# A change to a kernel

A Trainium2 kernel in raw Bass. Each change is traced through the code before it is run; then its result is given, and at the end why.

## The inputs

From the reference program:

~~~python
kernel_name = 'mk_decoder_preln_d1_seqx_r8_1b7959'
~~~

The reference program's inputs, by name, type and shape:

~~~text
x: float32 [128, 64, 128]
ctx_1024: float32 [128, 64, 128]
L0_attn_wq: float32 [128, 128]
L0_attn_bq: float32 [128]
L0_attn_wk: float32 [128, 128]
L0_attn_bk: float32 [128]
L0_attn_wv: float32 [128, 128]
L0_attn_bv: float32 [128]
L0_attn_wo: float32 [128, 128]
L0_attn_bo: float32 [128]
L0_xattn_Wq: float32 [128, 128]
L0_xattn_bq: float32 [128]
L0_xattn_Wk: float32 [128, 128]
L0_xattn_bk: float32 [128]
L0_xattn_Wv: float32 [128, 128]
L0_xattn_bv: float32 [128]
L0_xattn_Wo: float32 [128, 128]
L0_xattn_bo: float32 [128]
L0_ffn_norm_scale: float32 [128]
L0_ffn_w_router: float32 [8, 128]
L0_ffn_w_up: float32 [8, 512, 128]
L0_ffn_w_down: float32 [8, 128, 256]
~~~

## The kernel

This version passes the check below. Parts that the changes do not touch are left out, as marked.

~~~python
from contextlib import ExitStack
import math
import concourse.bass as bass
from concourse import mybir
F32, BF16 = mybir.dt.float32, mybir.dt.bfloat16
I32, U32 = mybir.dt.int32, mybir.dt.uint32
ALU = mybir.AluOpType
ACT = mybir.ActivationFunctionType
AX = mybir.AxisListType
P = 128
B, L, E, H = 128, 64, 128, 16
D = E // H
T = B * L
NT = T // P
GT = 4
NG = NT // GT
GW = GT * P
NE, HID, TOPK = 8, 256, 2
# ... lines 19 to 22 left out
XS = NXI // 2
# ... lines 24 to 29 left out
DEST, EXPERT, GATE, SLOPE, MEAN = E, E + 1, E + 3, E + 5, E + 6
# ... lines 31 to 48 left out
HALF = E // 2
def need(eng, sem, count):
    if not (isinstance(count, int) and count <= 0):
        eng.wait_ge(sem, count)
def bcast_rows(ap, rows, first, width):
    return bass.AP(ap.tensor, first, [[0, rows], [1, width]])
def build(nc, x, ctx_t, ctx_r, wqkv_p, b_all, wo, wq2, wk2, wv2t, wo2, bq2, bk2, bv2, scale, w_router, w_experts,
          tri, stri, ident, iota, dest, walk, place, late_in, out):
    with ExitStack() as ctx:
        def sb(name, shape, dt=F32):
            return ctx.enter_context(nc.sbuf_tensor(name, shape, dt))
# ... lines 60 to 67 left out
        wqkv = sb("wqkv", [P, 3 * E])
        wo_s, wq2_s, wk2_s, wv2t_s, wo2_s = (sb(n, [P, E]) for n in ("wo_s", "wq2_s", "wk2_s", "wv2t_s", "wo2_s"))
        bq2_s, bk2_s, bv2_s, scale_s = sb("bq2_s", [P, 1]), sb("bk2_s", [P, 1]), sb("bv2_s", [P, 1]), sb("scale_s", [P, 1])
        q_shift, wkk = sb("q_shift", [P, 3]), sb("wkk", [P, E + 1])
        wvo_s, bv2_wide = sb("wvo_s", [P, E]), sb("bv2_wide", [P, P])
        wr_s = sb("wr_s", [P, NE])
        w_s = sb("w_s", [P, NE * W_E])
        diag = w_s[:, 0:L * L].rearrange("p (t l) -> p t l", t=L)
        late = w_s[:, L * L:L * L + L // OCT * L].rearrange("p (t l) -> p t l", t=L // OCT)
        late_of = w_s[:, L * L + L // OCT * L:L * L + L // OCT * L + P]
        tri_s, stri_s, id_s = sb("tri_s", [P, P]), sb("stri_s", [P, P]), sb("id_s", [P, P])
        iota_s = sb("iota_s", [P, 162])
        row_of, tile_of_row, row_weight = (iota_s[:, 159 + j:160 + j] for j in range(3))
        iota2 = sb("iota2", [P, P, 2], BF16)
        tile2 = sb("tile2", [P, NT], BF16)
        walk_s = sb("walk_s", [P, (NTAB + 1) * NPAIR + 3])
        sums_of = walk_s[:, 0:NTAB * NPAIR].rearrange("p (m c) -> p m c", m=NTAB)
        pair_of = walk_s[:, NTAB * NPAIR:(NTAB + 1) * NPAIR]
        step_a, step_b, step_code = (walk_s[:, (NTAB + 1) * NPAIR + j:(NTAB + 1) * NPAIR + j + 1] for j in range(3))
# ... lines 87 to 91 left out
        ones3 = sb("ones3", [P, P], BF16)
# ... lines 93 to 95 left out
        vo_f, vo_r, vo_a, vo_b = (sb(f"vo_{n}", [3, E]) for n in ("f", "r", "a", "b"))
# ... lines 97 to 103 left out
        xh = sb("xh", [P, GT, E])
        xT = sb("xT", [P, GW])
        ex, rl = [sb(f"ex{i}", [P, 2 * E]) for i in range(2)], [sb(f"rl{i}", [P, 2 * E]) for i in range(2)]
        v8 = [sb(f"v8_{i}", [P, E]) for i in range(2)]
        qk = [sb(f"qk{i}", [P, GT, 2 * E]) for i in range(2)]
# ... lines 109 to 111 left out
        outer = [shared[:, i * D * E:(i + 1) * D * E] for i in range(GT)]
        R = sb("R", [P, (D + 1) * E])
        num = [sb(f"num{i}", [P, GT, E]) for i in range(2)]
        zq = sb("zq", [P, GT * E])
        den = sb("den", [P, GT * H])
        on = sb("on", [P, GT, E])
# ... lines 118 to 123 left out
        x2T, k2T = sb("x2T", [P, GW]), sb("k2T", [P, GW])
        ct = [sb(f"ct{i}", [P, GW]) for i in range(2)]
# ... lines 126 to 138 left out
        u_early = [qk[i // 2][:].rearrange("p t e -> p (t e)")[:, i % 2 * GW:(i % 2 + 1) * GW].rearrange("p (t e) -> p t e", t=GT)
# ... lines 140 to 149 left out
        cnt_m, sums = sb("cnt_m", [P, NTAB, NPAIR]), sb("sums", [P, NTAB])
# ... lines 151 to 194 left out
        LATE += 4 * P + 4 * E
        silu = [[shared[:, LATE + k * HID:LATE + (k + 1) * HID] for k in (2 * i, 2 * i + 1)] for i in range(2)]
        hid = [[sb(f"hid{i}_{k}", [P, HID]) for k in range(2)] for i in range(2)]
        w_tile = [[ct[i][:], u[i][:].rearrange("p t e -> p (t e)")] for i in range(2)]
        eq, gt = [sb(f"eq{i}", [P, 2, TOPK]) for i in range(2)], [sb(f"gt{i}", [P, 2]) for i in range(4)]
# ... lines 200 to 209 stand in the diff
        bias_ch = sem("bias_ch")
        setup, padded = sem("setup"), sem("padded")
        x_in = sems("x_in", 2)
        ct_in = sems("ct_in", 2)
        a_st, a_mv, a_ve, a_rs, a_xh = sem("a_st"), sem("a_mv"), sem("a_ve"), sem("a_rs"), sem("a_xh")
        a_ex = sem("a_ex")
        a_mr, a_nb, c_mr, c_nb = sem("a_mr"), sem("a_nb"), sem("c_mr"), sem("c_nb")
        a_tr, a_xT, a_proj, a_pev, a_f, a_outer = (sem(n) for n in ("a_tr", "a_xT", "a_proj", "a_pev", "a_f", "a_outer"))
        b_run, b_mul, b_red = sem("b_run"), sem("b_mul"), sem("b_red")
        b_keys, b_dots = sem("b_keys"), sem("b_dots")
        c_den, c_rden, c_on, c_tr, c_oT, c_y, c_x1, c_st, c_mv, c_ve, c_rs = (
            sem(n) for n in ("c_den", "c_rden", "c_on", "c_tr", "c_oT", "c_y", "c_x1", "c_st", "c_mv", "c_ve", "c_rs"))
        d_xh, d_tr, d_xT, d_k, d_kT, d_gram, d_gd = (
            sem(n) for n in ("d_xh", "d_tr", "d_xT", "d_k", "d_kT", "d_gram", "d_gd"))
        w_mean, w_ch, kk_ch, kk_mm, kk_w = (sem(n) for n in ("w_mean", "w_ch", "kk_ch", "kk_mm", "kk_w"))
# ... lines 225 to 228 left out
        fold_wide, fold_mm, fold_w, fold_ch = (sem(n) for n in ("fold_wide", "fold_mm", "fold_w", "fold_ch"))
# ... lines 230 to 248 left out
        b_o2 = bias3[:, E:2 * E]
        b_vo = vo3[:].unsqueeze(1).broadcast_to([P, GT, E])
        def settle(eng):
            eng.sem_inc(settled, 1)
        def grp(n, i=None):
            if i is None:
                return n, n % 2, n // 2
            return 2 * i + n, n % 2, i + n // 2
        FIRST, LAST = -2, NG + 1
        def slots(eng, slot):
            for n in range(FIRST, 4):
                slot(n, None)
            with eng.Fori(2, (NG - 2) // 2) as i:
                slot(0, i)
                slot(1, i)
            for n in range(NG - 2, LAST + 1):
                slot(n, None)
        def stage(n, i, shift):
            if i is None and not 0 <= n + shift < NG:
# ... lines 268 to 273 left out
        def cross_slots(slot):
            for n in range(-1, NG + 4):
                slot(n)
        def cross_stage(n, shift):
            return grp(n + shift) if 0 <= n + shift < NG else None
        def batches_at(slots, n):
            return [(b, GT * g, GT * ng) for b, (g, ng) in enumerate(BATCHES) if slots[b] == n]
        def expert_stage(n, i, shift):
            j, m = n + shift, NXI + n + shift
            if i is None:
                return (j, m - XS, m % NX, m // NX) if -XS <= j < NT else None
            return UNROLL * i + j, UNROLL * i + m - XS, m % NX, UNROLL // NX * i + m // NX
        def items_of(i, j):
            return (1,) if i is None and j == -XS else (0, 1)
        def new_pair(j):
            return [((2 * (j + XS) + h) % NX, (2 * (j + XS) + h) // NX) for h in range(2)]
        def expert_of(load, packs, n, i, shift, h):
            at = n if i is None else UNROLL * i + n
# ... lines 292 to 306 left out
        dyn = bass.ds
        block = ctx.enter_context(nc.Block())
        @block.sync
        def _(sp):
            def x_load(i):
                for k in range(2):
                    need(sp, x_in[k], i * 16)
                    sp.dma_start(X[:, bass.ds((2 * i + k) * GT, GT), :],
                                 x[:, bass.ds((2 * i + k) * GT, GT), :]).then_inc(x_in[k], 16)
            x_load(0)
            n_w = 0
            for dst, src in ((wqkv[:], wqkv_p), (id_s[:], ident), (b_wide, bcast_rows(b_all, P, 0, 3 * E)),
                             (bias_f, bcast_rows(b_all, 3, 3 * E, NBIAS))):
                sp.dma_start(dst, src).then_inc(const_in, 16)
            for dst, src in ((wo_s[:], wo), (wq2_s[:], wq2), (wk2_s[:], wk2), (wv2t_s[:], wv2t),
                             (wo2_s[:], wo2), (bq2_s[:], bq2), (bk2_s[:], bk2), (bv2_s[:], bv2), (scale_s[:], scale),
                             (wr_s[:], w_router), (tri_s[:], tri), (stri_s[:], stri),
                             (iota_s[:], iota), (dest_s[:], dest), (walk_s[:], walk), (place_s[:], place),
                             (late_of, late_in)):
                sp.dma_start(dst, src).then_inc(w_in, 16)
                n_w += 16
            assert n_w == N_W
            with sp.Fori(1, NG // 2) as i:
                x_load(i)
            for k in range(2):
                sp.dma_start(ct[k][:], ctx_t[:, k * GW:(k + 1) * GW]).then_inc(ct_in[k], 16)
            def gram_store(g, p, r):
                sp.wait_ge(d_gd, g + 1)
                settle(sp)
                need(sp, gram_out[p], 16 * r)
                sp.dma_start(bass.AP(gram_d.tensor, g * (GT * P * 2 * L), [[2 * L, P], [P * 2 * L, GT], [1, 2 * L]]),
                             gd[p][:].rearrange("p t a b -> p t (a b)")).then_inc(gram_out[p], 16)
            def gram_and_context(i):
                for k in range(2):
                    g, p, r = grp(k, i)
                    gram_store(g, p, r)
                    sp.wait_ge(d_k, g + 1)
                    sp.dma_start(ct[p][:], ctx_t[:, bass.ds((g + 2) * GW, GW)]).then_inc(ct_in[p], 16)
            def diagonals(first, last):
# ... lines 346 to 348 left out
                sp.dma_start(diag[a:a + n], bass.AP(gram_d.tensor, a * L * 2 * L, [[L * 2 * L, n], [2 * L + 1, L], [1, L]])
# ... lines 350 to 356 left out
            def ctx_load(g, p, r):
                sp.dma_start(ct[p][:], ctx_r[:, dyn(g * GW, GW)]).then_inc(ct_in[p], 16)
            for g in (NG - 2, NG - 1):
                if g == NG - 1:
                    sp.wait_ge(d_k, NG)
                    for early in range(2):
                        ctx_load(*grp(early))
                sp.wait_ge(d_gd, g + 1)
                for h in range(2 if g < NG - 1 else 1):
                    first_b = (g - DIAG_PARTS[-1][1]) * 2 * GT + h
                    sp.dma_start(bass.AP(gram_t.tensor, first_b * PITCH, [[2 * L, L], [2 * PITCH, GT], [1, 2 * L]]),
# ... lines 368 to 370 left out
            sp.dma_start(late, bass.AP(gram_t.tensor, 0, [[PITCH // OCT, P], [2 * L + 1, L // OCT], [1, L]])
# ... lines 372 to 375 left out
            def circ_load(g, p, r):
                for h in range(2 if g >= 2 else 1):
                    src = bass.AP(prob_d.tensor, g * (GT * 2 * 2 * L) + (h * 2 * L + 1), [[1, L], [2 * 2 * L, GT], [1, L]])
                    sp.dma_start(circ[p][h * L:(h + 1) * L, :, h * L:(h + 1) * L], src).then_inc(circ_in[p], 16)
            sp.wait_ge(mean_ch, MEAN_STEPS)
            sp.dma_start(bass.AP(prob_d.tensor, 0, [[2 * L, P], [1, 2 * L]]), prob2[:].rearrange("p a l -> p (a l)")
# ... lines 382 to 386 left out
            def row_store(g):
# ... lines 388 to 392 left out
                sp.dma_start(bass.AP(xs_d.tensor, t * P * ROW, [[ROW, P], [P * ROW, GT], [1, ROW]]),
                             xs[:, t:t + GT, :]).then_inc(xs_out, 16)
            for g in range(NG - 2):
# ... lines 396 to 400 left out
                if g in LOADED:
                    own = slice(LOADED.index(g) * W_E, (LOADED.index(g) + 1) * W_E)
# ... lines 403 to 405 left out
            for g in range(len(STORED), NG):
                row_store(g)
        @block.gpsimd
        def _(pool):
# ... lines 410 to 412 left out
            pool.memset(ones3[:], 1.0).then_inc(setup, 1)
# ... lines 414 to 429 left out
            def features(g, p, r, k):
# ... lines 431 to 435 left out
                nc.gpsimd.tensor_tensor(qk[p][:, k, :], ex[k % 2][:], rl[k % 2][:], ALU.add).then_inc(a_f, 1)
            def outer_product(g, p, r, k):
                t = GT * g + k
                pool.wait_ge(a_f, t + 1)
                pool.wait_ge(a_pev, 3 * t + 3)
                need(pool, b_run, t - GT + 1)
                kk = qk[p][:, k, E:2 * E].rearrange("p (h d) -> p h d", h=H)
                vv = v8[k % 2][:].rearrange("p (h e) -> p h e", h=H)
                nc.gpsimd.tensor_tensor(
                    outer[k].rearrange("p (h e d) -> p h e d", h=H, e=D), vv.unsqueeze(3).broadcast_to([P, H, D, D]),
                    kk.unsqueeze(2).broadcast_to([P, H, D, D]), ALU.mult).then_inc(a_outer, 1)
            def slot(n, i):
# ... lines 448 to 450 left out
                if i is None and n == -1:
# ... lines 452 to 476 left out
            def cross_slot(n):
                e = cross_stage(n, 0)
                if e:
                    g, p, r = e
                    own = slice(GT * g, GT * g + GT)
# ... lines 482 to 495 left out
            def gather(m):
# ... lines 497 to 503 left out
                nc.gpsimd.indirect_dma_start(xg[q], None, xs_d[:, :], bass.IndirectOffsetOnAxis(ap=rows, axis=0)
                                             ).then_inc(xg_in[q], 16)
            def write_rows(j):
                q = j % NX
                pool.wait_ge(x_y, XS + j + 1)
                settle(pool)
                nc.gpsimd.indirect_dma_start(
                    out[:, :], bass.IndirectOffsetOnAxis(ap=xg[(NXI + j) % NX][:, DEST:DEST + 1].bitcast(U32), axis=0),
                    yg[q], None).then_inc(yg_out[q], 16)
            pool.wait_ge(xs_out, 16 * NG)
            pool.wait_ge(r_idx, 1)
            settle(pool)
# ... lines 516 to 519 left out
            for j in range(NT):
                if j + AHEAD < NT:
                    gather(NXI + j + AHEAD)
                write_rows(j)
            for q in range(NX):
# ... lines 525 to 542 stand in the diff
                act.wait_ge(b_dots, 2 * g + 2)
                nc.scalar.activation(den[:], den[:], ACT.Copy, bias=ATT_EPS).then_inc(c_den, 1)
            def negative_mean(g, p, mv, mv_sem, mr, mr_sem):
                act.wait_ge(mv_sem, GT * g + GT)
                nc.scalar.activation(mr[:], mv[p][:, :, 0], ACT.Copy, scale=-1.0).then_inc(mr_sem, 1)
            def norm(g, p, rs, rs_sem, mr, mr_sem, nb, nb_sem, dst, dst_sem, own=GT):
                act.wait_ge(rs_sem, g + 1)
                act.wait_ge(mr_sem, g + 1)
                for k in range(own):
                    nc.scalar.activation(nb[p][:, k:k + 1], mr[:, k:k + 1], ACT.Copy, bias=1.0, scale=rs[p][:, k:k + 1]).then_inc(nb_sem, 1)
                for k in range(own):
                    act.wait_ge(nb_sem, GT * g + k + 1)
                    nc.scalar.activation(dst[:, k, :], X[:, bass.ds(GT * g + k, 1), :].rearrange("p a b -> p (a b)"),
                                         ACT.Identity, bias=nb[p][:, k:k + 1], scale=rs[p][:, k:k + 1]).then_inc(dst_sem, 1)
            def slot(n, i):
# ... lines 558 to 564 stand in the diff
                if a1:
                    a_evac_xT(*a1)
                if d:
                    negative_mean(d[0], d[1], mv_c, c_mv, mr_c, c_mr)
                if a1:
                    a_evac_proj(*a1, 0)
                if c:
                    act.wait_ge(c_tr, c[0] + 1)
                    need(act, c_y, c[0])
                    nc.scalar.activation(oT[:], bank[5][:], ACT.Copy).then_inc(c_oT, 1)
                if a1:
                    a_evac_proj(*a1, 1)
                if d:
                    g, p, r = d
                    need(act, d_tr, g)
                    norm(g, p, rs_c, c_rs, mr_c, c_mr, nb_c, c_nb, xh2, d_xh, GT // 2 if i is None and g == NG - 1 else GT)
# ... lines 581 to 587 stand in the diff
                    a_evac_proj(*a1, 2)
                if b:
                    denominators(*b)
                if a0:
                    g, p, r = a0
                    need(act, a_tr, g)
                    negative_mean(g, p, mv_a, a_mv, mr_a, a_mr)
                    norm(g, p, rs_a, a_rs, mr_a, a_mr, nb_a, a_nb, xh, a_xh)
                if a1:
                    a_evac_proj(*a1, 3)
                if d:
# ... lines 599 to 601 left out
                    nc.scalar.activation(gd[p][:], bank[6][:, 0:GT * L].rearrange("p (t l) -> p t l", t=GT)
                                         .unsqueeze(2).broadcast_to([P, GT, 2, L]), ACT.Copy, scale=1.0 / E).then_inc(d_gd, 1)
            slots(act, slot)
            act.wait_ge(d_gd, NG)
            first_b = (NG - 1 - DIAG_PARTS[-1][1]) * 2 * GT + 1
            act.dma_start(bass.AP(gram_t.tensor, first_b * PITCH, [[2 * L, L], [2 * PITCH, GT], [1, 2 * L]]),
                          gd[(NG - 1) % 2][L:2 * L].rearrange("p t a b -> p t (a b)")).then_inc(gram_out[(NG - 1) % 2], 16)
            def copy_u(g):
# ... lines 610 to 612 left out
                nc.scalar.activation(u_of(g).rearrange("p t e -> p (t e)") if g < PRE - 2 else
                                     u[g % 2][:].rearrange("p t e -> p (t e)"), bank[g % 2][:], ACT.Copy).then_inc(e_u, 1)
# ... lines 615 to 617 left out
            nc.scalar.activation(prob[:], scores[:], ACT.Exp, bias=neg_max[:, 0:1]).then_inc(prob_e, 1)
# ... lines 619 to 622 left out
            for g in range(2):
                src = bass.AP(prob_d.tensor, g * (GT * 2 * 2 * L) + (2 * L + 1), [[1, L], [2 * 2 * L, GT], [1, L]])
                act.dma_start(circ[g][L:2 * L, :, L:2 * L], src).then_inc(circ_in[g], 16)
            copy_u(PRE - 1)
            def cross_slot(n):
# ... lines 628 to 630 left out
                if m and m[0] >= NG - 2:
                    rows_of(m[0])
                if f:
# ... lines 634 to 636 left out
                    nc.scalar.activation(xrT[:], bank[3][:], ACT.Copy).then_inc(f_xT, 1)
                if m and m[0] < NG - 2:
# ... lines 639 to 643 left out
                if n == NG + 2:
                    for g in range(NG - 2, NG):
                        clear(g)
            def rows_of(g):
                act.wait_ge(e_nb, g + 1)
                for t in range(GT * g, GT * g + GT):
                    nc.scalar.activation(xs[:, t, 0:E], X[:, t, :], ACT.Identity, bias=nb_e[:, t:t + 1],
                                         scale=rs_e[:, 0, t:t + 1]).then_inc(f_xr, 1)
            def clear(g):
# ... lines 653 to 655 left out
                nc.scalar.activation(X[:, GT * g:GT * g + GT, :].rearrange("p t e -> p (t e)"),
                                     zero[:, 0:1].broadcast_to([P, GW]), ACT.Copy).then_inc(cleared, 1)
            cross_slots(cross_slot)
            for b in range(NT // NSORT):
                act.wait_ge(o_tile, b + 1)
                need(act, o_mm, b - 1)
                nc.scalar.activation(is_row[b % 2][:, :, 0], is_tile[b % 2], ACT.Copy, scale=row_of).then_inc(o_part, 1)
            packs_act = [None, None]
            def expert_slot(n, i):
                xt, up, own = (expert_stage(n, i, k) for k in (2, 1, 0))
                if xt and (i is not None or xt[0] >= 0):
                    held = [expert_of(nc.scalar.value_load, packs_act, n, i, 2, h) for h in range(2)]
                if xt:
                    j, t, q, r = xt
                    p, new = n % 2, i is None and j < 0
                    act.wait_ge(x_tr, t + 1)
                    need(act, x_up, 2 * t - 2)
                    cols = slice(items_of(i, j)[0] * P if new else 0, (1 + new) * P)
                    nc.scalar.activation(xgT[p][:, cols], bank[0][:, cols], ACT.Copy, scale=scale_s[:, 0:1]).then_inc(x_xT, 1)
                if xt and (i is not None or xt[0] >= 0):
                    j, t, q, r = xt
                    act.wait_ge(x_up, 2 * t - 2)
                    nc.scalar.activation(w_tile[n % 2][0], w_s[:, dyn(held[0] * W_E, 2 * HID)], ACT.Copy).then_inc(x_wa, 1)
                for h in range(2):
# ... lines 680 to 685 left out
                    if h == 0 and xt and (i is not None or xt[0] >= 0):
                        nc.scalar.activation(w_tile[n % 2][1][:, 0:HID], w_s[:, dyn(held[1] * W_E, HID)], ACT.Copy).then_inc(x_wa, 1)
                if own and (i is not None or own[0] >= 0):
# ... lines 689 to 691 left out
                    nc.scalar.activation(xl[p], xg[q][:, 0:E], ACT.Identity, scale=xg[q][:, SLOPE:SLOPE + 1],
                                         bias=xg[q][:, MEAN:MEAN + 1]).then_inc(x_xl, 1)
            expert_slots(act, expert_slot)
        @block.vector
        def _(dve):
            def fold_projection():
# ... lines 698 to 701 left out
                nc.vector.scalar_tensor_tensor(wqkv[:], b_wide, 1.0 / E, wqkv[:], ALU.mult, ALU.add).then_inc(w_ch, 1)
            def fold_queries():
                nc.vector.tensor_reduce(q_shift[:, 0:1], wq2_s[:], AX.X, ALU.add).then_inc(kk_ch, 1)
# ... lines 705 to 709 left out
                nc.vector.tensor_scalar(wq2_s[:], wq2_s[:], q_shift[:, 2:3], None, ALU.add).then_inc(kk_ch, 1)
            def split_biases():
                n = 0
                def step(ins):
                    nonlocal n
                    n += 1
                    ins.then_inc(bias_ch, 1)
                    dve.wait_ge(bias_ch, n)
                step(nc.vector.tensor_copy(bias_p[0][:], bias_f))
                step(nc.vector.tensor_tensor(bias_r, bias_f, bias_p[0][:], ALU.subtract))
                step(nc.vector.tensor_copy(bias_p[1][:], bias_r))
                step(nc.vector.tensor_tensor(bias_a, bias_r, bias_p[1][:], ALU.subtract))
                step(nc.vector.tensor_copy(bias_p[2][:], bias_a))
                step(nc.vector.tensor_scalar(bias_b, bias_p[0][:], id_s[0:3, 0:1], None, ALU.mult))
                step(nc.vector.scalar_tensor_tensor(bias_r, bias_p[1][:], id_s[0:3, 1:2], bias_b, ALU.mult, ALU.add))
                dve.wait_ge(padded, 2)
                step(nc.vector.scalar_tensor_tensor(bias3[0:3, :], bias_p[2][:], id_s[0:3, 2:3], bias_r, ALU.mult, ALU.add))
            def stats(g, p, st, st_sem, mv, mv_sem, seen, per_group):
                need(dve, mv_sem, GT * g)
                settle(dve)
                for k in range(GT):
                    nc.vector.bn_stats(st[:, k, :], X[:, bass.ds(GT * g + k, 1), :].rearrange("p a b -> p (a b)")
                                       ).then_inc(st_sem, 1)
            def moments(g, p, st, st_sem, mv, mv_sem, seen, per_group):
                dve.wait_ge(st_sem, GT * g + GT)
                need(dve, seen, per_group * (g - 1))
                settle(dve)
# ... lines 737 to 744 left out
                    nc.vector.bn_aggr(mv_e[:, GT * g + k, :], st_e[:, k, :]).then_inc(e_mv, 1)
            def times_q(g, p, r, k):
                t = GT * g + k
                need(dve, b_red, t)
                dve.wait_ge(b_run, t + 1)
# ... lines 750 to 756 stand in the diff
                dve.wait_ge(b_mul, t + 1)
                if k == 0:
                    need(dve, c_on, g - 1)
                nc.vector.tensor_reduce(num[p][:, k, :], R[:, 0:D * E].rearrange("p (x d) -> p x d", d=D), AX.X, ALU.add
                                        ).then_inc(b_red, 1)
# ... lines 762 to 769 stand in the diff
                nc.vector.tensor_reduce(den[:], zq[:].rearrange("p (x d) -> p x d", d=D), AX.X, ALU.add).then_inc(b_dots, 1)
            def split_fold():
                dve.wait_ge(fold_mm, 1)
                n = 0
                def step(ins):
                    nonlocal n
# ... lines 776 to 782 stand in the diff
                step(nc.vector.tensor_tensor(vo_a[:], vo_r[:], vo_p[1][:], ALU.subtract))
                step(nc.vector.tensor_copy(vo_p[2][:], vo_a[:]))
                step(nc.vector.tensor_scalar(vo_b[:], vo_p[0][:], id_s[0:3, 0:1], None, ALU.mult))
                step(nc.vector.scalar_tensor_tensor(vo_r[:], vo_p[1][:], id_s[0:3, 1:2], vo_b[:], ALU.mult, ALU.add))
# ... lines 787 to 793 stand in the diff
                need(dve, c_tr, g)
                dve.wait_ge(b_red, GT * g + GT)
                nc.vector.tensor_tensor(
                    on[:].rearrange("p t (h d) -> p (t h) d", h=H), num[p][:].rearrange("p t (h d) -> p (t h) d", h=H),
                    rden.unsqueeze(2).broadcast_to([P, GT * H, D]), ALU.mult).then_inc(c_on, 1)
            def add_attention(g, p, r):
                dve.wait_ge(c_y, g + 1)
                dve.wait_ge(a_xh, GT * g + GT)
                xg = X[:, bass.ds(GT * g, GT), :]
                nc.vector.tensor_tensor(xg, xg, bank[6][:].rearrange("p (t e) -> p t e", t=GT), ALU.add
                                        ).then_inc(c_x1, 1)
            def slot(n, i):
# ... lines 806 to 816 stand in the diff
                    dve.wait_ge(x_in[p], 16 * r + 16)
                    stats(g, p, st_a, a_st, mv_a, a_mv, a_nb, GT)
                if b:
                    sum_heads(*b, 1)
# ... lines 821 to 823 left out
                if i is None and n == FIRST:
                    fold_projection()
                    split_biases()
                if i is None and n == -1:
                    dve.wait_ge(w_in, N_W)
                    nc.vector.tensor_copy(bv2_wide[:], bv2_s[:, 0:1].broadcast_to([P, P])).then_inc(fold_wide, 1)
                    fold_queries()
                if i is None and n == NG:
                    split_fold()
                if b:
                    times_q(*b, 2)
                if c:
                    add_attention(*c)
                if b:
                    sum_heads(*b, 2)
                if c:
                    dve.wait_ge(c_x1, c[0] + 1)
                    stats(c[0], c[1], st_c, c_st, mv_c, c_mv, c_nb, GT)
                if b:
                    times_q(*b, 3)
# ... lines 844 to 850 stand in the diff
            nc.vector.tensor_copy(xs[:, :, DEST:DEST + 1].bitcast(U32), dest_s[:].unsqueeze(2)).then_inc(s_gate, 1)
            nc.vector.tensor_scalar(wr_s[:], wr_s[:], scale_s[:, 0:1], None, ALU.mult).then_inc(setup, 1)
            nc.vector.tensor_copy(stri_b[:], stri_s[:]).then_inc(setup, 1)
            nc.vector.tensor_scalar(select[:, 0:NT], iota_s[:, 0:NT], tile_of_row, row_weight, ALU.is_equal, ALU.mult).then_inc(setup, 1)
# ... lines 855 to 861 left out
            def last_rows(g, p):
                half = slice(GT // 2, GT)
# ... lines 864 to 873 left out
            last_rows(NG - 1, (NG - 1) % 2)
# ... lines 875 to 900 left out
            falling = bass.AP(prob[:].tensor, L - 1, [[L, P], [0, 2], [-1, L - 1]])
# ... lines 902 to 909 left out
            def first_choice(b, t, m):
                at, chain, sel = SEL_PICKED * (b // 2), f_sel[b % 2], selection[b % 2]
                own = slice(t, t + m)
# ... lines 913 to 924 left out
            def second_choice(b, t, m):
                at, chain, sel = SEL_PICKED * (b // 2), f_sel[b % 2], selection[b % 2]
                own = slice(t, t + m)
# ... lines 928 to 1077 left out
            dve.wait_ge(cleared, NG)
            packs_dve = [None, None]
            def expert_slot(n, i):
                fetch, up, down = (expert_stage(n, i, k) for k in (2, 1, -1))
                if fetch and (i is not None or fetch[0] >= 0):
# ... lines 1083 to 1085 left out
                if down:
                    j, t, q, r = down
                    p, gate = (n - 1) % 2, gt[(n - 1) % 4]
                    if i is None and j < 0:
# ... lines 1090 to 1103 left out
                    else:
                        dve.wait_ge(x_xl, j + 1)
                        if i is None and j == 0:
# ... lines 1107 to 1115 left out
                        if i is not None:
# ... lines 1117 to 1122 left out
                if up:
                    j, t, q, r = up
                    p, new = (n + 1) % 2, i is None and j < 0
                    dve.wait_ge(x_tr, t + 1)
                    for h in items_of(i, j):
                        if new:
                            row, item = xg[new_pair(j)[h][0]], item_x[:, 2 * (j + XS) + h:2 * (j + XS) + h + 1]
                        else:
                            row, item = xg[q], item_r[:, dyn(j, 1), h]
                        nc.vector.scalar_tensor_tensor(eq[p][:, h, :], row[:, EXPERT:EXPERT + TOPK], item,
                                                       row[:, GATE:GATE + TOPK], ALU.is_equal, ALU.mult
                                                       ).then_inc(x_eq, 2 // len(items_of(i, j)))
                    dve.wait_ge(x_eq, 2 * t + 2)
                    own = slice(items_of(i, j)[0], 2)
# ... lines 1137 to 1144 left out
        @block.tensor
        def _(pe):
            def mm(o, l, r, start=True, stop=True):
                return nc.tensor.matmul(o, l, r, start=start, stop=stop, skip_group_check=True)
            def transposes(o, src):
# ... lines 1150 to 1192 stand in the diff
                    mm(bank[of][:], ones3[:], ones3[:].unsqueeze(1).broadcast_to([P, 512 // P, P]))
            def slot(n, i):
# ... lines 1195 to 1238 stand in the diff
                    need(pe, d_gd, g - 1)
                    if i is None and g == 0:
                        pe.wait_ge(bias_ch, 8)
                    mm(bank[6][:], ones3[:], b_o, True, False)
                    for k in range(GT):
                        last = mm(bank[6][:, k * P:(k + 1) * P], oT[:, k * P:(k + 1) * P], wo_s[:], False, k == GT - 1)
# ... lines 1245 to 1247 left out
                if d:
                    g, p, r = d
                    if i is None and g == NG - 1:
# ... lines 1251 to 1253 left out
                    if i is None and g == NG - 1:
# ... lines 1255 to 1259 left out
                if i is None and n == -1:
# ... lines 1261 to 1263 left out
                if d:
                    g = d[0]
                    pe.wait_ge(d_xT, g + 1)
                    pe.wait_ge(d_kT, g + 1)
                    if i is not None:
                        pe.wait_ge(c_x1, g + 2)
                    else:
                        pe.wait_ge(c_x1, min(g + 2, NG))
                    for k in range(GT):
                        for h in range(2):
                            cols = slice(k * P + h * L, k * P + h * L + L)
                            last = mm(bank[6][h * L:h * L + L, k * L:(k + 1) * L], k2T[:, cols], x2T[:, cols])
# ... lines 1276 to 1278 left out
            mm(bank[1][:, 0:3 * E], ones_f[:], wqkv[:]).then_inc(w_mean, 1)
            slots(pe, slot)
            def v_product(g, p, r):
                pe.wait_ge(ct_in[p], 16 * (NG // 2 + 1) + 16 * r)
                need(pe, e_u, g - 1)
                mm(bank[p][:], ones3[:], b_vo, True, False)
                for k in range(GT):
                    last = mm(bank[p][:, k * P:(k + 1) * P], ct[p][:, k * P:(k + 1) * P], wvo_s[:], False, k == GT - 1)
                last.then_inc(e_v, 1)
            pe.wait_ge(b_mul, NT)
            pe.wait_ge(fold_w, 1)
            pe.wait_ge(fold_ch, 9)
# ... lines 1291 to 1293 left out
            mm(bank[4][:, 0:L], ones_f[:], mean_early[:], True, False)
            keep_warm(7, 18)
            pe.wait_ge(mean_ch, MEAN_READY)
            mm(bank[4][:, 0:L], ones_f[:], mean_late[:], False, True).then_inc(mean_mm, 1)
            mm(bank[3][:, 0:L], late_of, mean_late[:]).then_inc(mean_mm, 1)
# ... lines 1299 to 1303 left out
            def cross_slot(n):
                v, e, f, sc = (cross_stage(n, k) for k in (1, 0, -2, -3))
                if n in (NG, NG + 1):
                    keep_warm(0, 5)
                if e:
# ... lines 1309 to 1312 left out
                    for k in range(GT):
                        last = mm(bank[2][:, k * P:(k + 1) * P], circ[p][:, k, :], u_of(g)[:, k, :])
# ... lines 1315 to 1317 left out
                    if g == NG - 1:
# ... lines 1319 to 1353 left out
            mm(bank[0][:, 0:NPAIR], ones_f[0:NPAIR, :], wide_f[0:NPAIR, 0:NPAIR]).then_inc(r_mm, 1)
            pe.wait_ge(r_ch, TILE_READY)
            mm(bank[2][:, 0:NXI], ones_f[0:NPAIR, :], wide_f[0:NPAIR, NPAIR:2 * NPAIR]).then_inc(r_mm, 1)
# ... lines 1357 to 1367 left out
            mm(bank[3][:, 0:NT + NXI], row_t, select[:]).then_inc(r_mm, 1)
            pe.wait_ge(r_ch, BEGUN_READY)
            mm(bank[4][:, 0:5 * NT], ones_f[0:NPAIR, :], begun[0:NPAIR].rearrange("p m j -> p (m j)")).then_inc(r_mm, 1)
            keep_warm(5, 4)
            pe.wait_ge(r_ch, MASK_READY)
            nc.tensor.transpose(bank[6][:, 0:P], new_mask[:], id_s[:]).then_inc(r_mm, 1)
# ... lines 1374 to 1395 left out
            def expert_slot(n, i):
# ... lines 1397 to 1400 left out
                if up:
# ... lines 1402 to 1407 left out
                    for h in items_of(i, j):
                        need(pe, x_h, 2 * t - 3 + h)
                        for c in range(4):
                            last = mm(bank[1 + 2 * p + h][:, c * P:(c + 1) * P], up_weights(n, i, h, c),
# ... lines 1412 to 1415 left out
                if down:
# ... lines 1417 to 1419 left out
                    for h in items_of(i, j):
                        pe.wait_ge(x_h, 2 * t + h + 1)
                        for k in range(2):
                            last = mm(bank[6 + p][:, h * P:(h + 1) * P], hid[p][h][:, k * P:(k + 1) * P],
# ... lines 1424 to 1437 left out
    for last, now in zip(walk, walk[1:]):
# ... lines 1439 to 1444 left out
PAIR_AT, HELD, FRESH = pair_walk()
# ... lines 1446 to 1456 left out
_NAMES = ("x", "ctx_t", "ctx_r", "wqkv_p", "b_all", "wo", "wq2", "wk2", "wv2t", "wo2", "bq2", "bk2", "bv2", "scale",
          "w_router", "w_experts", "tri", "stri", "ident", "iota", "dest", "walk", "place", "late_in")
def _arrays(**v):
    import numpy as np
    f = np.ascontiguousarray
    a = {k: np.asarray(w) for k, w in v.items()}
    s, t = np.arange(P)[:, None], np.arange(P)[None, :]
    iota = np.zeros((P, 162), np.float32)
    iota[:, :159] = np.arange(159)
    iota[:, 159] = np.arange(P)
    iota[:, 160] = np.arange(P) % NT
    iota[:, 161] = np.where(np.arange(P) < NT, 1, P)
    p, c = np.arange(P)[:, None], np.arange(NPAIR)[None, :]
    before = np.zeros((NPAIR + 1, NPAIR))
# ... lines 1471 to 1474 left out
    walk, place = np.zeros((P, NTAB + 1, NPAIR)), np.zeros((P, 2 * NT + NXI))
    steps = np.zeros((P, 3))
    for k, pair in enumerate(PAIR_AT):
        last = [before[ends(k - 1, h)] if k else 0 for h in range(2)]
        walk[k] = [before[k], before[ends(k, 0)] - last[0], before[ends(k, 1)] - last[1],
                   before[ends(k, FRESH[k])] if k else before[0], np.arange(NPAIR) == pair]
        step = [a - b for a, b in zip(HELD[k], HELD[k - 1] if k else [0, 0])]
        steps[k] = [step[0], step[1], step[0] + NE * step[1]]
    place[:, 0:NT] = P * np.arange(NT)
    place[:, NT:2 * NT] = P * np.arange(NT) + p
    place[:, 2 * NT:] = np.array(NEW_EXPERT) + 1
    return {
        "dest": (p * NT + np.arange(NT)[None, :]).astype(np.uint32),
        "walk": np.concatenate([walk.reshape(P, -1), steps], axis=1).astype(np.float32),
        "place": place.astype(np.float32),
# ... lines 1490 to 1497 stand in the diff
        "wo2": a["L0_xattn_Wo"], "bq2": a["L0_xattn_bq"].reshape(P, 1), "bk2": a["L0_xattn_bk"].reshape(P, 1),
        "scale": a["L0_ffn_norm_scale"].reshape(P, 1), "w_router": f(a["L0_ffn_w_router"].T),
        "w_experts": np.concatenate([
            a["L0_ffn_w_up"].transpose(2, 0, 1).reshape(E, NE, 2 * HID),
            a["L0_ffn_w_down"].reshape(NE, E, 2, P).transpose(3, 0, 2, 1).reshape(P, NE, 2 * E)], axis=2).reshape(P, NE * W_E),
        "tri": ((s <= t) & (s // L == t // L)).astype(np.float32),
        "stri": (s < t).astype(np.float32),
        "ident": np.eye(P, dtype=np.float32),
        "iota": iota,
        "late_in": (t == EARLY_B + s // OCT).astype(np.float32),
    }
def kernel(**inputs):
    import numpy as _np
# ... lines 1511 to 1522 left out
~~~

## The check

Each version is built for the chip and then run in the instruction-level simulator with its race detector on. The run must end, and the outputs must be finite and agree with the reference within bounds. A version can fail by a data race, a semaphore race, a deadlock, NaN or inf, wrong values, a read of memory that it has not written, or a refusal by the build. The simulator fills memory that was never written with NaN and refuses most reads of bytes that still belong to an earlier tile.

## Change 1, to the kernel above

~~~diff
--- before.py
+++ after.py
@@ -200,10 +200,10 @@
         y0 = sb("y0", [P, E])
         def psum(name, banks=1):
             return ctx.enter_context(nc.psum_tensor(name, [P, banks * 512], F32))
-        bank = [psum("bank0"), psum("bank1")]
-        run = psum("run", 2)
-        bank += [run[:, i * 512:(i + 1) * 512] for i in range(2)] + [psum(f"bank{i}") for i in range(4, 8)]
-        rden = bank[4][:, 0:GT * H]
+        run = [psum("run0", 2), psum("run1", 2)]
+        bank = [run[0][:, 0:512], psum("bank1"), run[1][:, 0:512], run[1][:, 512:1024], psum("bank4"), psum("bank5"),
+                psum("bank6"), run[0][:, 512:1024]]
+        rden = bank[6][:, 0:GT * H]
         settled = sem("settled")
         const_in = sem("const_in")
         w_in = sem("w_in")
@@ -525,18 +525,19 @@
                 pool.wait_ge(yg_out[q], 16 * NT // NX)
         @block.scalar
         def _(act):
+            v_halves = bass.AP(bank[1][:].tensor, 0, [[512, P], [HALF + 2 * E, 2], [1, HALF]])
             def a_evac_xT(g, p, r):
                 act.wait_ge(a_tr, g + 1)
                 need(act, a_proj, GT * g)
-                nc.scalar.activation(xT[:], bank[0][:], ACT.Copy).then_inc(a_xT, 1)
+                nc.scalar.activation(xT[:], bank[5][:], ACT.Copy).then_inc(a_xT, 1)
             def a_evac_proj(g, p, r, k):
                 t = GT * g + k
                 act.wait_ge(a_proj, t + 1)
                 need(act, a_f, t - 1)
-                nc.scalar.activation(ex[k % 2][:], bank[1][:, 0:2 * E], ACT.Relu, scale=-1.0).then_inc(a_pev, 1)
-                nc.scalar.activation(rl[k % 2][:], bank[1][:, 0:2 * E], ACT.Relu).then_inc(a_pev, 1)
+                nc.scalar.activation(ex[k % 2][:], bank[1][:, HALF:HALF + 2 * E], ACT.Relu, scale=-1.0).then_inc(a_pev, 1)
+                nc.scalar.activation(rl[k % 2][:], bank[1][:, HALF:HALF + 2 * E], ACT.Relu).then_inc(a_pev, 1)
                 need(act, a_outer, t - 1)
-                nc.scalar.activation(v8[k % 2][:], bank[1][:, 2 * E:3 * E], ACT.Copy).then_inc(a_pev, 1)
+                nc.scalar.activation(v8[k % 2][:].rearrange("p (c x) -> p c x", c=2), v_halves, ACT.Copy).then_inc(a_pev, 1)
                 act.wait_ge(a_pev, 3 * t + 1)
                 nc.scalar.activation(ex[k % 2][:], ex[k % 2][:], ACT.Exp, scale=-1.0).then_inc(a_ex, 1)
             def denominators(g, p, r):
@@ -558,7 +559,7 @@
                 a0, a1, b, c, d = (stage(n, i, s) for s in (2, 1, 0, -1, -2))
                 if i is None and n == 1:
                     act.wait_ge(kk_mm, 1)
-                    nc.scalar.activation(wkk[:], bank[7][:, 0:E + 1], ACT.Copy).then_inc(kk_w, 1)
+                    nc.scalar.activation(wkk[:], bank[6][:, 0:E + 1], ACT.Copy).then_inc(kk_w, 1)
                 if i is None and n == NG:
                     act.wait_ge(fold_mm, 1)
                     nc.scalar.activation(wvo_s[:], bank[1][:, 0:E], ACT.Copy).then_inc(fold_w, 1)
@@ -581,7 +582,7 @@
                 if d:
                     act.wait_ge(d_k, d[0] + 1)
                     need(act, d_gram, d[0])
-                    nc.scalar.activation(k2T[:], bank[7][:], ACT.Identity, bias=wkk[:, E:E + 1]).then_inc(d_kT, 1)
+                    nc.scalar.activation(k2T[:], bank[4][:], ACT.Identity, bias=wkk[:, E:E + 1]).then_inc(d_kT, 1)
                     act.wait_ge(d_tr, d[0] + 1)
                     nc.scalar.activation(x2T[:], bank[5][:], ACT.Copy).then_inc(d_xT, 1)
                 if a1:
@@ -750,7 +751,7 @@
                 qq = qk[p][:, k, 0:E].rearrange("p (h d) -> p h d", h=H)
                 nc.vector.tensor_tensor(
                     R[:, 0:D * E].rearrange("p (h e d) -> p h e d", h=H, e=D),
-                    run[:].rearrange("p (h e d) -> p h e d", h=H, e=D),
+                    run[k % 2][:].rearrange("p (h e d) -> p h e d", h=H, e=D),
                     qq.unsqueeze(2).broadcast_to([P, H, D, D]), ALU.mult).then_inc(b_mul, 1)
             def sum_heads(g, p, r, k):
                 t = GT * g + k
@@ -762,8 +763,8 @@
             def key_dots(g, p, r):
                 dve.wait_ge(b_keys, g + 1)
                 nc.vector.tensor_tensor(
-                    zq[:].rearrange("p (k b x) -> p b k x", k=GT, b=2), bank[4][:].rearrange("p (b k x) -> p b k x", b=2, k=GT),
-                    qk[p][:, :, 0:E].rearrange("p k (b x) -> p b k x", b=2), ALU.mult).then_inc(b_dots, 1)
+                    zq[:].rearrange("p (k c x) -> p c k x", k=GT, c=2), bank[4][:].rearrange("p (c k x) -> p c k x", c=2, k=GT),
+                    qk[p][:, :, 0:E].rearrange("p k (c x) -> p c k x", c=2), ALU.mult).then_inc(b_dots, 1)
             def sum_dots(g, p, r):
                 dve.wait_ge(b_dots, 2 * g + 1)
                 need(dve, c_rden, g)
@@ -776,7 +777,7 @@
                     n += 1
                     ins.then_inc(fold_ch, 1)
                     dve.wait_ge(fold_ch, n)
-                step(nc.vector.tensor_copy(vo_f[:], bank[0][0:3, 0:E]))
+                step(nc.vector.tensor_copy(vo_f[:], bank[4][0:3, 0:E]))
                 step(nc.vector.tensor_copy(vo_p[0][:], vo_f[:]))
                 step(nc.vector.tensor_tensor(vo_r[:], vo_f[:], vo_p[0][:], ALU.subtract))
                 step(nc.vector.tensor_copy(vo_p[1][:], vo_r[:]))
@@ -787,7 +788,8 @@
                 step(nc.vector.scalar_tensor_tensor(vo3[0:3, :], vo_p[2][:], id_s[0:3, 2:3], vo_r[:], ALU.mult, ALU.add))
             def inverses(g, p, r):
                 dve.wait_ge(c_den, g + 1)
-                need(dve, c_on, g)
+                need(dve, d_gd, g - 1)
+                need(dve, c_x1, g)
                 nc.vector.reciprocal(rden, den[:]).then_inc(c_rden, 1)
             def quotients(g, p, r):
                 dve.wait_ge(c_rden, g + 1)
@@ -806,11 +808,16 @@
                 a0, a1, b, c = (stage(n, i, s) for s in (2, 1, 0, -1))
                 if b:
                     times_q(*b, 0)
+                    sum_heads(*b, 0)
+                if c:
+                    if i is None and c[0] == 0:
+                        dve.wait_ge(kk_w, 1)
+                    inverses(*c)
+                if b:
+                    times_q(*b, 1)
                 if c:
                     quotients(*c)
                 if b:
-                    sum_heads(*b, 0)
-                    times_q(*b, 1)
                     key_dots(*b)
                 if a0:
                     g, p, r = a0
@@ -844,7 +851,6 @@
                 if c:
                     moments(c[0], c[1], st_c, c_st, mv_c, c_mv, c_nb, GT)
                 if b:
-                    inverses(*b)
                     sum_heads(*b, 3)
             slots(dve, slot)
             dve.wait_ge(w_in, N_W)
@@ -1150,43 +1156,37 @@
                 for k in range(GT):
                     last = nc.tensor.transpose(o[:, k * P:(k + 1) * P], src[:, k, :], id_s[:])
                 return last
-            def turn_quotients():
-                settle(pe)
-                for k in range(GT):
-                    for b in range(2):
-                        for c in range(2):
-                            own = slice(c * HALF, c * HALF + HALF)
-                            last = mm(bank[5][own, k * P + b * HALF:k * P + b * HALF + HALF],
-                                      on[own, k, b * HALF:b * HALF + HALF], id_s[own, own])
-                return last
             def running_sums(g, p, r, k):
                 t = GT * g + k
                 pe.wait_ge(a_outer, t + 1)
-                need(pe, b_mul, t)
+                need(pe, b_mul, t - 1)
                 settle(pe)
-                for b in range(2):
-                    for c in range(2):
-                        own = slice(b * L, b * L + L)
-                        last = mm(run[c * L:c * L + L, b * 512:b * 512 + 512], tri_s[own, own], outer[k][own, c * 512:c * 512 + 512])
+                for c in range(2):
+                    for row in range(2):
+                        own, to = slice(row * L, row * L + L), (row + c) % 2 * L
+                        last = mm(run[k % 2][to:to + L, c * 512:c * 512 + 512], tri_s[own, own],
+                                  outer[k][own, c * 512:c * 512 + 512])
                 last.then_inc(b_run, 1)
             def key_sums(g, p, r):
                 pe.wait_ge(a_f, GT * g + GT)
-                need(pe, c_on, g)
-                for b in range(2):
-                    for c in range(2):
-                        last = mm(bank[4][c * L:c * L + L, b * GT * HALF:(b + 1) * GT * HALF], tri_s[:, b * L:b * L + L],
-                                  qk[p][:, :, E + c * HALF:E + c * HALF + HALF])
+                need(pe, b_dots, 2 * g - 1)
+                need(pe, d_kT, g - 2)
+                settle(pe)
+                for c in range(2):
+                    for row in range(2):
+                        own, to = slice(row * L, row * L + L), (row + c) % 2 * L
+                        last = mm(bank[4][to:to + L, c * GT * HALF:(c + 1) * GT * HALF], tri_s[own, own],
+                                  qk[p][own, :, E + c * HALF:E + (c + 1) * HALF])
                 last.then_inc(b_keys, 1)
             def project(g, p, r, k):
                 t = GT * g + k
                 if k == 0:
                     pe.wait_ge(a_xT, g + 1)
                 need(pe, a_pev, 3 * t)
-                mm(bank[1][:, E:3 * E], xT[:, k * P:(k + 1) * P], wqkv[:, E:3 * E])
-                for b in range(2):
-                    for c in range(2):
-                        last = mm(bank[1][c * L:c * L + L, b * HALF:b * HALF + HALF], xT[:, k * P + b * L:k * P + b * L + L],
-                                  wqkv[:, c * HALF:c * HALF + HALF])
+                mm(bank[1][:, 0:2 * E], xT[:, k * P:(k + 1) * P], wqkv[:, 0:2 * E])
+                for h in range(2):
+                    last = mm(bank[1][h * L:h * L + L, 2 * E:3 * E], xT[:, k * P + (1 - h) * L:k * P + (1 - h) * L + L],
+                              wqkv[:, 2 * E:3 * E])
                 last.then_inc(a_proj, 1)
             def keep_warm(of, times):
                 for _ in range(times):
@@ -1195,44 +1195,55 @@
                 a1, b, c, d = (stage(n, i, s) for s in (1, 0, -1, -2))
                 if i is None and n == 0:
                     pe.wait_ge(kk_ch, 4)
-                    mm(bank[7][:, 0:E], wk2_s[:], wq2_s[:])
-                    mm(bank[7][:, E:E + 1], wq2_s[:], bk2_s[:]).then_inc(kk_mm, 1)
+                    mm(bank[6][:, 0:E], wk2_s[:], wq2_s[:])
+                    mm(bank[6][:, E:E + 1], wq2_s[:], bk2_s[:]).then_inc(kk_mm, 1)
                 if i is None and n == NG:
                     pe.wait_ge(a_pev, 3 * NT)
                     pe.wait_ge(fold_wide, 1)
                     mm(bank[1][:, 0:E], wv2t_s[:], wo2_s[:])
-                    mm(bank[0][:, 0:E], ones3[:], b_o2, True, False)
-                    mm(bank[0][:, 0:E], bv2_wide[:], wo2_s[:], False, True).then_inc(fold_mm, 1)
+                    pe.wait_ge(b_dots, 2 * NG - 1)
+                    mm(bank[4][:, 0:E], ones3[:], b_o2, True, False)
+                    mm(bank[4][:, 0:E], bv2_wide[:], wo2_s[:], False, True).then_inc(fold_mm, 1)
                 if a1:
                     pe.wait_ge(a_xh, GT * a1[0] + GT)
                     need(pe, a_xT, a1[0])
-                    transposes(bank[0], xh).then_inc(a_tr, 1)
+                    need(pe, d_xT, a1[0] - 3)
+                    transposes(bank[5], xh).then_inc(a_tr, 1)
                 if b:
                     running_sums(*b, 1)
-                    key_sums(*b)
                 if a1:
                     if i is None and a1[0] == 0:
                         pe.wait_ge(w_ch, 2)
                     project(*a1, 0)
-                if d:
-                    g, p, r = d
-                    pe.wait_ge(ct_in[p], 16 * r + 16)
-                    need(pe, d_kT, g)
-                    if i is None and g == 0:
-                        pe.wait_ge(kk_w, 1)
-                    mm(bank[7][:], wkk[:, 0:E], ct[p][:]).then_inc(d_k, 1)
+                if b:
+                    key_sums(*b)
                 if a1:
                     project(*a1, 1)
                 if i is None and n == NG:
                     pe.wait_ge(b_mul, NT)
                     keep_warm(2, 10)
                 if c:
+                    if a1:
+                        pe.wait_ge(a_xT, a1[0] + 1)
                     pe.wait_ge(c_on, c[0] + 1)
-                    turn_quotients().then_inc(c_tr, 1)
+                    transposes(bank[5], on).then_inc(c_tr, 1)
                 if i is None and n == NG:
                     keep_warm(2, 2)
                 if b:
                     running_sums(*b, 2)
+                if d:
+                    g, p, r = d
+                    pe.wait_ge(ct_in[p], 16 * r + 16)
+                    need(pe, d_kT, g)
+                    if i is None:
+                        need(pe, b_dots, 2 * min(g + 2, NG - 1) + 1)
+                    else:
+                        pe.wait_ge(b_dots, 2 * (g + 2) + 1)
+                    if i is None and g == 0:
+                        pe.wait_ge(kk_w, 1)
+                    if i is None and n == NG:
+                        pe.wait_ge(fold_ch, 1)
+                    mm(bank[4][:], wkk[:, 0:E], ct[p][:]).then_inc(d_k, 1)
                 if c:
                     g = c[0]
                     pe.wait_ge(c_oT, g + 1)
@@ -1490,8 +1501,8 @@
         "x": f(a["x"].reshape(NT, P, E).transpose(1, 0, 2)),
         "ctx_t": f(a["ctx_1024"].reshape(T, E).T),
         "ctx_r": f(a["ctx_1024"][:, ::-1].reshape(T, E).T),
-        "wqkv_p": np.concatenate([a["L0_attn_wq"], a["L0_attn_wk"], a["L0_attn_wv"]], axis=1),
-        "b_all": np.concatenate([a["L0_attn_bq"], a["L0_attn_bk"], a["L0_attn_bv"], a["L0_attn_bo"],
+        "wqkv_p": np.concatenate([a["L0_attn_wv"][:, :HALF], a["L0_attn_wq"], a["L0_attn_wk"], a["L0_attn_wv"][:, HALF:]], axis=1),
+        "b_all": np.concatenate([a["L0_attn_bv"][:HALF], a["L0_attn_bq"], a["L0_attn_bk"], a["L0_attn_bv"][HALF:], a["L0_attn_bo"],
                                  a["L0_xattn_bo"]]),
         "bv2": a["L0_xattn_bv"].reshape(P, 1),
         "wo": a["L0_attn_wo"], "wq2": f(a["L0_xattn_Wq"].T), "wk2": f(a["L0_xattn_Wk"].T), "wv2t": f(a["L0_xattn_Wv"].T),
~~~

### Trace

1. Hunks in diff order.
- PSUM map: `run[0]` = `bank[0]` + `bank[7]`, `run[1]` = `bank[2]` + `bank[3]`; `rden` moves from `bank[4]` to `bank[6]`.
- ACT: new `v_halves`; `xT` is read from `bank[5]`; q|k from `bank[1]` columns 64:320; `wkk` from `bank[6]`; `k2T` from `bank[4]`.
- DVE: `times_q` reads `run[k % 2]`; `key_dots` is renamed only; `vo_f` comes from `bank[4]`; `inverses` swaps `c_on` for `d_gd`, `c_x1` and moves to stage c of the next slot.
- PE: `turn_quotients` is removed; `running_sums`, `key_sums`, `project` are rewritten; `kk_mm` goes to `bank[6]`, the fold to `bank[4]`; both transposes write `bank[5]`; `d_k` writes `bank[4]`.
- Host: `wqkv_p` and `b_all` become v_lo|q|k|v_hi.

2. Constants. T = 8192, NT = 64, NG = 16, HALF = 64, GW = 512. Slot n has a1 = n+1, b = n, c = n-1, d = n-2. PSUM: 2+2+1+1+1+1 = 8 banks, which fits. `v_halves` has row step 512, blocks at columns 0 and 320, ending at 384, inside the row.

3. Layout of `project`. The first matmul writes columns 0:256 (v_lo, q, k[0:64]) with normal rows. The second writes columns 256:384 (k[64:128], v_hi), and partitions `h*L` receive the tokens of half `1-h`. So q is normal, k_lo and v_lo are normal, k_hi and v_hi are row-swapped. Heads 8 to 15 are features 64:128, so k and v of one head share partitions and `outer_product` stays consistent. The later `start=True` matmuls clear only written-bits of `bank[1]`; the Trainium skill, PSUM — Partial Sum Buffer, states that data stays, and nothing accumulates here.

4. `running_sums`. c = 1 covers `outer` columns 512:1024, heads 8 to 15. Row 0 then holds token half 1 and goes to `to` = (0+1)%2·64 = 64; row 1 goes to 0. The swap is undone, both diagonal blocks of `tri` are equal, and `run` now matches the normal q in `times_q`. `key_sums` does the same with columns `c*256`, and `key_dots` reads it as (c k x). Normal q also explains the plain `transposes(bank[5], on)`. The values agree.

5. Row tiles in one bank. In `running_sums`, for c = 0, row 0 (operand partitions 0:64) and row 1 (64:128) both write `run[..][:, 0:512]`, one bank. Before the change each row tile had its own bank (`b*512`). The same skill page quotes that different row tiles cannot access one bank at once, while its measured error is for one bank × quadrant. In `running_sums` the pairs sharing a bank write partitions 0:64 and 64:128, different quadrants. In `key_sums` all four matmuls write `bank[4]`:
- c0 row0 → partitions 0:64, columns 0:256
- c0 row1 → 64:128, columns 0:256
- c1 row0 → 64:128, columns 256:512
- c1 row1 → 0:64, columns 256:512

The second and third matmuls are consecutive, use different row tiles, and write the same bank and quadrants 2 and 3. No semaphore stands between them; only `last` increments. The old `key_sums` used `tri_s[:, b*L:...]` with all 128 rows, one row tile, so this is new. The removed `turn_quotients` wrote both row tiles into `bank[5]`, but row tile c always kept partitions `own`, so it never shared a quadrant. This is a bank conflict at the first `key_sums`, slot 0.

6. Double-buffered `run`. `need(pe, b_mul, t - 1)`: t = 5 writes `run[1]`, last read by `times_q` of t = 3, which brings `b_mul` to 4 = t-1. t = 0 and 1 need nothing. `bank[0]` and `bank[7]` have no other printed user in the slots. `keep_warm(2, 10)` follows `b_mul` ≥ 64. Closed by that wait.

7. `bank[5]` in PE order per slot: a-transpose, on-transpose, d-transpose (lines 1251 to 1259 are left out).
- The a-transpose of a1 follows the `x2T` read of the previous slot, d = a1-4, which gives `d_xT` = a1-3. The wait matches. ACT issues the `oT` read earlier on its FIFO queue.
- The on-transpose waits `a_xT` ≥ a1+1. In slot 15 there is no a1; the last reader is `x2T` of d = 12, and PE waited `d_xT` ≥ 13 for the gram in slot 14. Slot 16 is covered by `d_xT` ≥ 14 likewise.
- The d-transpose follows `pe.wait_ge(c_oT, g + 1)`.

8. `bank[4]` across engines.
- `key_sums(g)` waits `b_dots` ≥ 2g-1, the `key_dots` of g-1, and `d_kT` ≥ g-2, the `k2T` read of d = g-3. For g = 5 these are 9 and 3.
- `d_k` of d waits `b_dots` ≥ 2(d+2)+1, the `key_dots` of the same slot, capped at 31, and `d_kT` ≥ d.
- The fold in slot 16 waits `b_dots` ≥ 31. The `k2T` read of d = 13 is covered by the gram's `d_kT` ≥ 14 in slot 15. `d_k` of 14 waits `fold_ch` ≥ 1, the `vo_f` copy. Slot 17 waits `d_kT` ≥ 15, later still.
These pairs are ordered.

9. `rden` in `bank[6]`. `inverses(c)` waits `d_gd` ≥ c-1, the `gd` read of gram c-2 from the previous slot, and `c_x1` ≥ c, `add_attention(c-1)`. Slot n-1 holds gram d = n-3 = c-2, so the count fits. `quotients(c-1)` precedes `add_attention(c-1)` through `c_on`, `c_tr`, `c_oT`, `c_y`, replacing the dropped `c_on` wait. PE overwrites `bank[6]` with `b_o` only after `c_on` ≥ c+1, so `rden` has been read. The gram of d = c-1 waits `c_x1` ≥ c+1. For c = 0, `kk_w` ≥ 1 orders the write after the `wkk` read, and the `b_o` matmul inherits that through `c_on`.

10. `den`. `sum_dots(g)` needs `c_rden` ≥ g; `inverses(g-1)` is issued earlier in the same DVE slot. The position of the `sum_dots` call is in left-out lines 821 to 823, after `inverses`.

11. Cycles. DVE `inverses(c)` needs `c_den` and `d_gd` from ACT's previous slot; `c_den` needs `b_dots` from the previous slot, and `d_gd` needs the gram, `c_x1` and `d_kT` from the previous slot. DVE order is `times_q` 1, `quotients`, `key_dots`; PE order is `running_sums` 1, `key_sums`, on-transpose, `running_sums` 2, `d_k`. `d_k` needs `key_dots`, which needs only `b_keys`. `key_sums` needs `a_f` of group b; the GpSimd slot is left out. `running_sums` 2 needs `b_mul` ≥ t-1, met by `times_q` 0. In slot 16 `split_fold` needs `fold_mm`, issued first on PE. No printed cycle appears.

12. Weighing. Layout, cross-engine waits and cycles close. What remains is step 5: consecutive matmuls of different row tiles into `bank[4]`, quadrants 2 and 3, with no wait, on every group. The Trainium skill leaves that ordering to software and reports a collision. Whether the detector models this TensorE pair is uncertain, and the `settle(pe)` lines do not separate them. The forecast is a PSUM bank conflict in the first `key_sums`, with a pass as the next most likely result.

Verdict before the run: it fails with a data race (chance of passing: 42 in 100).

### Result

The version failed with a data race.

~~~text
PsumBankConflict: PSUM bank conflict (core 0): PE WRITE(bank4) and the earlier PE WRITE(bank4) both use PSUM bank 5, partitions 64-95, and nothing orders them: the earlier instruction is PE instruction #36 and engine PE is only synchronized with PE instructions through #27. PSUM collision: two Tensor Engine matmuls from different row tiles (stationary operands at SBUF partitions 64 and 0, tiling mode 64x64) write the same PSUM bank quadrant (partitions 64-127 and 64-127) without ordering. The PE array runs different row tiles of one tiling mode concurrently; on trn2 this is NRT error 1004 (PSUM_COLLISION) at 4 or more fp32 columns per matmul and silently wrong sums at 1-2 columns.
Prior Instruction I-7153 :  PE Matmult out=[dt.float32@bank4_set+32768:[[512, 64], [1, 256]]] in=[dt.float32@qk0_set+65664:[[1024, 64], [256, 4], [1, 64]], dt.float32@tri_s_set+8256:[[128, 64], [1, 64]]] start_tensor_calc=True stop_tensor_calc=True tile_size=(64, 64) tile_position=(64, 64) 
Current Instruction I-7154 :  PE Matmult out=[dt.float32@bank4_set+33024:[[512, 64], [1, 256]]] in=[dt.float32@qk0_set+192:[[1024, 64], [256, 4], [1, 64]], dt.float32@tri_s_set:[[128, 64], [1, 64]]] start_tensor_calc=True stop_tensor_calc=True tile_size=(64, 64) tile_position=(0, 64) 
~~~

## Trying a fix

Step 5 found this: instructions I-7153 and I-7154 are its second and third `key_sums` matmuls, stationary partitions 64 and 0, both into `bank4`, partitions 64-127. A repair needs one row tile for all four; full-height operands supply it without a wait, since `tri_s` is zero off its diagonal blocks.

~~~diff
--- before.py
+++ after.py
@@ -1176,6 +1176,6 @@
                     for row in range(2):
                         own, to = slice(row * L, row * L + L), (row + c) % 2 * L
-                        last = mm(bank[4][to:to + L, c * GT * HALF:(c + 1) * GT * HALF], tri_s[own, own],
-                                  qk[p][own, :, E + c * HALF:E + (c + 1) * HALF])
+                        last = mm(bank[4][to:to + L, c * GT * HALF:(c + 1) * GT * HALF], tri_s[:, own],
+                                  qk[p][:, :, E + c * HALF:E + (c + 1) * HALF])
                 last.then_inc(b_keys, 1)
             def project(g, p, r, k):
~~~

All four matmuls now contract over 128 partitions, so they share one row tile, as the old `key_sums` did. The zero blocks of `tri` leave each sum unchanged, and `to` still undoes the swap. `running_sums` keeps 64-row tiles, but the pairs sharing a bank stay in different quadrants. The risk is a later fault hidden by this first one, in the new bank map or the left-out `d` transposes. A pass is more likely. Chance of passing: 77 in 100.

The patched version passed the check.

The pass confirms the single row tile in `key_sums`; the patched version was not run on a chip. The patch cures the fault and gives up the 64-row tiles of `key_sums`, so its four matmuls no longer run as separate row tiles. "A repair needs one row tile for all four" is too strict: a semaphore wait between the second and third matmuls would also order that pair. No other printed place needs mending.

## Why change 1 failed

The rule comes from the message and from the skill page that step 5 quotes: different row tiles of one tiling mode run concurrently, and their unordered writes to one bank × quadrant collide, even at disjoint columns. These matmuls write 256 fp32 columns each, so a chip would be harmed too.

Before the change, `tri_s[:, b * L:b * L + L]` gave `key_sums` all 128 rows, hence one row tile. `running_sums` gave each row tile its own bank; it now shares a bank only between disjoint quadrants. The page also quotes a stricter AWS rule, per bank; `running_sums` still breaks it in the patched version, so the pass shows only that the simulator accepts that case.

The trace in hindsight. Step 5 decided it: it listed the four `key_sums` writes and picked out the pair that the message names. The result settles the doubt of step 12: the detector models this TensorE pair. The patched version leaves `running_sums` and the waits of steps 6 to 9 unchanged and passes in the simulator, which agrees with those steps. Step 7 rested on the unprinted d-transpose, step 10 on the unprinted `sum_dots` call, and step 11 on the unprinted GpSimd slot.

To carry over. When a change splits a matmul into row tiles or reroutes their output partitions, list for each matmul its operand start partition, PSUM bank and output quadrants. Writes from two different row tiles of one tiling mode to one bank × quadrant must be ordered, for example by a wait between them, even at disjoint columns.
